# A change to a kernel

A Trainium2 kernel in Tile. Each change is traced through the code before it is run; then its result is given, and at the end why.

## The inputs

From the reference program:

~~~python
kernel_name = 'mk_xattn_seq_d1_seqx_r4_95ed9b'
~~~

The reference program's inputs, by name, type and shape:

~~~text
x: float32 [4, 512, 512]
ctx_2048: float32 [4, 512, 512]
mask_BxS2_bf1: bool [4, 512]
L0_xattn_ln1_w: float32 [512]
L0_xattn_ln1_b: float32 [512]
L0_xattn_q_w: float32 [512, 512]
L0_xattn_q_b: float32 [512]
L0_xattn_k_w: float32 [512, 512]
L0_xattn_k_b: float32 [512]
L0_xattn_v_w: float32 [512, 512]
L0_xattn_v_b: float32 [512]
L0_xattn_cproj_w: float32 [512, 512]
L0_xattn_cproj_b: float32 [512]
L0_xattn_ln2_w: float32 [512]
L0_xattn_ln2_b: float32 [512]
L0_xattn_fc_w: float32 [512, 2048]
L0_xattn_fc_b: float32 [2048]
L0_xattn_proj_w: float32 [2048, 512]
L0_xattn_proj_b: float32 [512]
~~~

## The kernel

This version passes the check below.

~~~python
from contextlib import ExitStack
import numpy as np
import concourse.bass as bass
import concourse.tile as tile
from concourse import mybir
from concourse.bass import ts
from concourse.masks import make_identity
from concourse._compat import with_exitstack
F32 = mybir.dt.float32
U8 = mybir.dt.uint8
AF = mybir.ActivationFunctionType
ALU = mybir.AluOpType
PSUM = bass.MemoryType.PSUM
FMAX = float(np.finfo(np.float32).max)
EPS = 1e-5
P = 128
B, L, D, H = 4, 512, 512, 16
HD = D // H
INNER = 4 * D
NT = L // P
ND = D // P
NG = ND
HG = H // NG
NF = INNER // P
NQ = 4
FQ = NF // NQ
NI = P // HD
NW = B * NG
SPLIT = 1
FIRST = 2
IN_G = (1, 3, 5, 7)
IN_XE = (25, 27, 29, 31)
BY_ACT = ((1, 1), (1, 2))
NORM_ACT = BY_ACT + ((2, 0), (2, 1))
MW = 8
WARM = 9
PW = 2 * NT * HG * HD
LN1W, LN1B, QB, KB, LN2W, LN2B, FCB = 0, 4, 8, 12, 16, 20, 24
NVEC = 24 + NF
@with_exitstack
def xattn_block(ctx: ExitStack, tc: tile.TileContext, x, encT, mask, q_w, k_w, v_w, c_w, fc_w, p_w, vecs, rows, out):
    nc = tc.nc
    scale = float(np.float32(1.0) / np.sqrt(HD).astype(np.float32))
    def pools(stack, **bufs):
        return [stack.enter_context(tc.tile_pool(name=n, bufs=k)) for n, k in bufs.items()]
    const, keep, hids, tiles, small = pools(ctx, const=1, keep=1, hids=6, tiles=4, small=4)
    dram = ctx.enter_context(tc.tile_pool(name="dram", bufs=1, space=bass.MemoryType.DRAM))
    att = ctx.enter_context(ExitStack())
    one, two, five = pools(att, one=1, two=2, five=5)
    banks = [ctx.enter_context(tc.tile_pool(name=n, bufs=4, space=PSUM)) for n in ("ps_acc", "ps_last")]
    ctx.enter_context(tc.manual_schedule())
    ident = const.tile([P, P], F32, tag="ident", name="ident")
    vec = const.tile([P, NVEC], F32, tag="vec", name="vec")
    row = const.tile([P, 3, D], F32, tag="row", name="row")
    m8 = one.tile([P, L], U8, tag="m8", name="m8")
    nhalf = const.tile([P, NT], F32, tag="nhalf", name="nhalf")
    qb = const.tile([P, NG], F32, tag="qb", name="qb")
    wc = one.tile([P, ND, D], F32, tag="wc", name="wc")
    xe = one.tile([P, NI * (PW + 2 * HD)], F32, tag="xe", name="xe")
    gt = const.tile([P, NI * (PW + 2 * HD)], F32, tag="gt", name="gt")
    eT, xT = (xe[:, i * ND * L : (i + 1) * ND * L].rearrange("p (d l) -> p d l", d=ND) for i in range(2))
    gT = [gt[:, i * FQ * L : (i + 1) * FQ * L].rearrange("p (k l) -> p k l", k=FQ) for i in range(2)]
    pbt = const.tile([P, NF * D], F32, tag="pbt", name="pbt")
    ptt = const.tile([P, 3 * (NF // 2) * (D // 2)], F32, tag="ptt", name="ptt")
    pb = pbt.rearrange("p (c i n) -> p c i n", c=NF // 2, i=2)
    pt = ptt.rearrange("p (s c n) -> p s c n", s=3, c=NF // 2)
    ys = const.tile([P, 3, 2, L // 2], F32, tag="ys", name="ys")
    wsum = const.tile([P, 2, 3, 2, P], F32, tag="wsum", name="wsum")
    def k_q(w, i):
        n = w % 4 * 2 + i
        return pbt[:, n * D : (n + 1) * D]
    def mlp_w(n):
        n = n % MW + MW
        return pbt[:, n * D : (n + 1) * D]
    def score_tile():
        n = count[2] % 6
        count[2] += 1
        n = n // 2 * 4 + n % 2
        return ptt[:, n * D : (n + 1) * D]
    def score_pair():
        n = (count[2] - 1) % 6 // 2 * 4
        return ptt[:, n * D : (n + 2) * D]
    def kqv_w(w, i):
        n = 4 * i + 2 + w % 2
        return ptt[:, n * D : (n + 1) * D].rearrange("p (d f) -> p d f", d=ND)
    S = {}
    count = [0, 0, 0, 0, 0, 0]
    Q = [nc.sync]
    def acc_tile(name):
        n = count[5]
        count[5] += len(banks) > 1
        return banks[n // 4 % len(banks)].tile([P, D], F32, tag="acc", name=name)
    def ln_stat(key, t, src):
        if t == 0:
            S["mv", key] = small.tile([P, NT, 2], F32, tag="mv", name=f"mv{key[0]}_{key[1]}")
        st = small.tile([P, 6], F32, tag="st", name=f"st{key[0]}_{key[1]}_{t}")
        nc.vector.bn_stats(st, src)
        nc.vector.bn_aggr(S["mv", key][:, t, :], st)
    def ln_rs(key):
        ve = small.tile([P, NT], F32, tag="ve", name=f"ve{key[0]}_{key[1]}")
        nc.gpsimd.tensor_scalar(ve, S["mv", key][:, :, 1], EPS, 1.0, ALU.add, ALU.mult)
        rs = small.tile([P, NT], F32, tag="rs", name=f"rs{key[0]}_{key[1]}")
        nc.gpsimd.tensor_tensor(rs, ve, nhalf, ALU.pow)
        S["rs", key] = rs
        if key in NORM_ACT:
            nm = small.tile([P, NT], F32, tag="nm", name=f"nm{key[0]}_{key[1]}")
            nc.gpsimd.tensor_tensor(nm, S["mv", key][:, :, 0], rs, ALU.mult)
            nc.gpsimd.tensor_scalar(nm, nm, -1.0, 0.0, ALU.mult, ALU.add)
            S["nm", key] = nm
    def ln_norm(key, t, dst, src):
        if key in NORM_ACT and (key != (2, 0) or t < 2):
            nc.scalar.activation(
                dst, src, AF.Identity, bias=S["nm", key][:, t : t + 1], scale=S["rs", key][:, t : t + 1]
            )
            return
        nc.vector.tensor_scalar(
            dst, src, S["mv", key][:, t, 0:1], S["rs", key][:, t : t + 1], ALU.subtract, ALU.mult
        )
    def ln_turn(key, d, xn, dst):
        w, bi = (LN1W, LN1B) if key[0] == 1 else (LN2W, LN2B)
        tp = acc_tile(f"tp{key[0]}_{key[1]}_{d}")
        for t in range(NT):
            nc.tensor.transpose(tp[:, ts(t, P)], xn[t][:, ts(d, P)], ident)
        wd, bd = vec[:, w + d : w + d + 1], vec[:, bi + d : bi + d + 1]
        if d in (1, 2) and key not in BY_ACT:
            nc.vector.tensor_scalar(dst[:, d, :], tp, wd, bd, ALU.mult, ALU.add)
        else:
            nc.scalar.activation(dst[:, d, :], tp, AF.Identity, bias=bd, scale=wd)
    def queue(b):
        return Q[0] if b else nc.sync
    def load_enc(b):
        for d in range(ND):
            queue(b).dma_start(out=eT[:, d, :], in_=encT[b, ts(d, P), :])
    def load_x(b):
        S["xn", b] = [tiles.tile([P, D], F32, tag="xn", name=f"xn1_{b}_{t}") for t in range(NT)]
        for t in range(NT):
            queue(b).dma_start(out=S["xn", b][t], in_=x[b, ts(t, P), :])
    def ln1(b, part):
        xn = S["xn", b]
        for t in range(NT):
            if part == 2:
                ln_norm((1, b), t, xn[t], xn[t])
            elif t // 2 == part:
                ln_stat((1, b), t, xn[t])
        if part == 1:
            ln_rs((1, b))
    def ln1_turn(b, d):
        ln_turn((1, b), d, S["xn", b], xT)
    def load_mask(b, queue):
        queue.dma_start(out=m8, in_=mask[b : b + 1, :].broadcast_to([P, L]))
    def make_mb(b):
        mb = one.tile([P, L], F32, tag="mb", name=f"mb_{b}")
        nc.vector.tensor_scalar(mb, m8, 0.0, FMAX, ALU.is_equal, ALU.mult)
        if b + 1 < B:
            load_mask(b + 1, nc.gpsimd)
        S["mb", b] = mb
    def load_w(w, queue=None, names=("wk", "wq", "wv")):
        if w >= NW:
            return
        g = w % NG
        for i, (n, src) in enumerate((("wk", k_w), ("wq", q_w), ("wv", v_w))):
            if n in names:
                S[n, w] = kqv_w(w, i)
                (queue or Q[0]).dma_start(out=S[n, w], in_=src[:, g, :, :])
    def prep_k(w):
        b, g = divmod(w, NG)
        kT = k_q(w, 0)
        acc = acc_tile(f"acck_{w}")
        for d in range(ND):
            nc.tensor.matmul(acc, S["wk", w][:, d, :], eT[:, d, :], start=(d == 0), stop=(d == ND - 1))
        load_w(w + 2, names=("wk",))
        nc.scalar.activation(kT, acc, AF.Identity, bias=vec[:, KB + g : KB + g + 1], scale=1.0)
        S["kT", w] = kT
    def prep_q(w):
        b, g = divmod(w, NG)
        qT = k_q(w, 1)
        acc = acc_tile(f"accq_{w}")
        for d in range(ND):
            nc.tensor.matmul(acc, S["wq", w][:, d, :], xT[:, d, :], start=(d == 0), stop=(d == ND - 1))
        load_w(w + 2, names=("wq",))
        nc.scalar.activation(qT, acc, AF.Identity, bias=qb[:, g : g + 1], scale=-scale)
        S["qT", w] = qT
    def prep_v(w):
        b = w // NG
        v = five.tile([P, NT, P], F32, tag="v", name=f"v_{w}")
        acc = acc_tile(f"accv_{w}")
        for t in range(NT):
            for d in range(ND):
                nc.tensor.matmul(
                    acc[:, ts(t, P)], eT[:, d, ts(t, P)], S["wv", w][:, d, :],
                    start=(d == 0), stop=(d == ND - 1),
                )
        load_w(w + 2, names=("wv",))
        nc.scalar.copy(v, acc.rearrange("p (t f) -> p t f", t=NT))
        S["v", w] = v
        if w:
            v_bias(w)
    def v_bias(w):
        v, bias = S["v", w], row[:, 2, ts(w % NG, P)]
        nc.gpsimd.tensor_tensor(v, v, bias[:, None, :].broadcast_to([P, NT, P]), ALU.add)
    def scores(w, qt):
        qT, kT = S["qT", w], S["kT", w]
        S["sc", w, qt] = [acc_tile(f"sc_{w}_{qt}_{h}") for h in range(HG)]
        for h in range(HG):
            r = slice(h * HD, (h + 1) * HD)
            nc.tensor.matmul(S["sc", w, qt][h], qT[r, ts(qt, P)], kT[r, :], start=True, stop=True)
    def soften(w, qt, *heads):
        for h in heads:
            s = score_tile()
            mn = small.tile([P, 1], F32, tag="mn", bufs=2 * HG, name=f"mn_{w}_{qt}_{h}")
            nc.vector.tensor_tensor_reduce(
                out=s, in0=S["sc", w, qt][h], in1=S["mb", w // NG], scale=1.0, scalar=FMAX,
                op0=ALU.add, op1=ALU.min, accum_out=mn,
            )
            nc.scalar.activation(s, s, AF.Exp, bias=mn, scale=-1.0, accum_out=S["sums", w][:, qt, h : h + 1])
            if h % 2:
                S["ps", w, qt, h // 2] = score_pair()
    def turn(w, qt, k):
        tb = S["tb", w, qt // 2]
        tv = tb[:, :, :PW].rearrange("p j (a t h q) -> p a h t j q", a=2, t=NT, h=HG)
        nc.vector.transpose(tv[:, qt % 2, 2 * k : 2 * k + 2], S["ps", w, qt, k])
    def block(w, half, fill):
        q0, q1 = 2 * half, 2 * half + 1
        if half == 0:
            S["sums", w] = small.tile([P, NT, HG], F32, tag="sums", name=f"sums_{w}")
        tb = S["tb", w, half] = two.tile([P, NI, PW + 2 * HD], F32, tag="tb", name=f"tb_{w}_{half}")
        scores(w, q0)
        scores(w, q1)
        soften(w, q0, 0, 1, 2, 3)
        soften(w, q1, 0, 1)
        turn(w, q0, 0)
        soften(w, q1, 2, 3)
        turn(w, q0, 1)
        fill(0)
        turn(w, q1, 0)
        rs = small.tile([P, 2, HG], F32, tag="rsum", name=f"rsum_{w}_{half}")
        nc.vector.reciprocal(rs, S["sums", w][:, 2 * half : 2 * half + 2, :])
        rr = one.tile([P, 2, HG, HD], F32, tag="rr", name=f"rr_{w}_{half}")
        nc.scalar.copy(rr, rs[:, :, :, None].broadcast_to([P, 2, HG, HD]))
        turn(w, q1, 1)
        nc.vector.transpose(
            tb[:, :, PW:].rearrange("p j (a q) -> p a j q", a=2), rr.rearrange("p a h d -> p (a h d)")
        )
        waiting.append((w, half))
        fill(1)
        exchange()
        fill(2)
    waiting, held = [], {}
    def target(w, half):
        pair = 2 * w + half
        return "gt" if pair in IN_G else "xe" if pair in IN_XE else "pT"
    def exchange():
        while waiting and target(*waiting[0]) not in held:
            w, half = waiting.pop(0)
            held[target(w, half)] = w, half
            copies(w, half)
    def copies(w, half):
        tb, to = S["tb", w, half], target(w, half)
        if to == "pT":
            pT = one.tile([P, NI, PW + 2 * HD], F32, tag="pT", name=f"pT_{w}_{half}")
        else:
            pT = (gt if to == "gt" else xe).rearrange("p (i n) -> p i n", i=NI)
        for i in range(NI):
            nc.gpsimd.tensor_copy(pT[ts(i, HD), i], tb[ts(i, HD), i])
        for d in range(1, NI):
            for i in (0, 2, 1, 3):
                j = (i + d) % NI
                q = nc.scalar if w == NW - 1 and half and i % 2 else nc.sync
                q.dma_start(out=pT[ts(j, HD), i], in_=tb[ts(i, HD), j])
        S["pT", w, half] = pT
    def attend(w, half):
        b, g = divmod(w, NG)
        if g == 0 and half == 0:
            S["oT", b] = one.tile([P, NG, L], F32, tag="oT", name=f"oT_{b}")
        v, pT = S["v", w], S["pT", w, half]
        av = acc_tile(f"av_{w}_{half}")
        o = S["oT", b][:, g, ts(half, 2 * P)]
        shape, kw = "p (a i q) -> p a i q", dict(a=2, i=NI)
        pv = pT[:, :, :PW].rearrange("p i (a t h q) -> p t h a i q", a=2, t=NT, h=HG)
        p = [[pv[:, t, h] for h in range(HG)] for t in range(NT)]
        r = pT[:, :, PW:].rearrange("p i (a q) -> p a i q", a=2)
        for t in range(NT):
            for h in range(HG):
                nc.tensor.matmul(
                    av[ts(h, HD), : 2 * P].rearrange(shape, **kw), v[:, t, ts(h, HD)], p[t][h],
                    start=(t == 0), stop=(t == NT - 1),
                )
        o, a = o.rearrange(shape, **kw), av[:, : 2 * P].rearrange(shape, **kw)
        nc.vector.tensor_tensor(o, a, r, ALU.mult)
        del held[target(w, half)]
        exchange()
    def add_row(h, i):
        nc.gpsimd.tensor_tensor(h, h, row[:, i, :], ALU.add)
    def stays(b, t):
        return b == 0 or b == SPLIT and t < 2
    def load_h(b, *ts_):
        if ("xa", b) not in S:
            S["xa", b] = dram.tile([L, D], F32, tag=f"xa{b}", name=f"xa{b}")
        for t in ts_:
            if b == B - 1:
                S["h", b, t] = k_q(t // 2, t % 2)
            else:
                pool, tag = (hids, "hid") if stays(b, t) else (tiles, "xn")
                S["h", b, t] = pool.tile([P, D], F32, tag=tag, name=f"h_{b}_{t}")
            Q[0].dma_start(out=S["h", b, t], in_=x[b, ts(t, P), :])
            if stays(b, t):
                S["hid", b, t] = S["h", b, t]
    def c_bias(b):
        for t in range(NT):
            add_row(S["h", b, t], 0)
    def cproj(b, t):
        h = S["h", b, t]
        acc = acc_tile(f"accc_{b}_{t}")
        for g in range(NG):
            nc.tensor.matmul(acc, S["oT", b][:, g, ts(t, P)], wc[:, g, :], start=(g == 0), stop=(g == NG - 1))
        nc.vector.tensor_tensor(h, acc, h, ALU.add)
        if not stays(b, t):
            (nc.sync if b == B - 1 else nc.gpsimd).dma_start(out=S["xa", b][ts(t, P), :], in_=h)
    def load_xn(b):
        for t in range(NT):
            S["h", b, t] = tiles.tile([P, D], F32, tag="xn", name=f"hn_{b}_{t}")
            Q[0].dma_start(out=S["h", b, t], in_=S["xa", b][ts(t, P), :])
    def load_hid(b, ts_):
        for t in ts_:
            if ("hid", b, t) not in S:
                S["hid", b, t] = hids.tile([P, D], F32, tag="hid", name=f"hid_{b}_{t}")
            Q[0].dma_start(out=S["hid", b, t], in_=S["xa", b][ts(t, P), :])
        for t in ts_:
            add_row(S["hid", b, t], 1)
    def stat2(b, t):
        ln_stat((2, b), t, S["h", b, t])
    def norm2(b, t):
        h = S["h", b, t]
        y = tiles.tile([P, D], F32, tag="xn", name=f"xn2_{b}_{t}") if stays(b, t) else h
        S.setdefault(("yn", b), {})[t] = y
        ln_norm((2, b), t, y, h)
    def proj_bias(b):
        for t in range(NT):
            if stays(b, t):
                add_row(S["hid", b, t], 1)
    def ln2_turn(b, d):
        if d == 0:
            S["yT", b] = keep.tile([P, ND, L], F32, tag="yT", name=f"yT_{b}")
        ln_turn((2, b), d, S["yn", b], S["yT", b])
    weights, products = [], []
    all_k = range(FQ)
    steps = [(n, 0, q, all_k) for n, q in (
        ("fc", 0), ("fc", 1), ("p", 0), ("fc", 2), ("p", 1), ("fc", 3), ("p", 2)
    )]
    steps += [
        ("fc", SPLIT, 0, (0, 1)), ("p", 0, 3, all_k), ("fc", SPLIT, 0, (2, 3)), ("fc", SPLIT, 1, all_k),
        ("p", SPLIT, 0, all_k), ("p", SPLIT, 1, all_k),
    ]
    for name, b, q, ks in steps:
        for n, k in enumerate(ks):
            last = len(products) + (n if name == "fc" else NT - 1)
            weights.append((name, b, q * FQ + k, last))
        products += [(name, b, q, k) for k in ks]
    weights += [("p", SPLIT, FIRST * FQ + k, None) for k in range(MW)]
    def load_mlp():
        while count[0] < len(weights) and (count[0] < MW or weights[count[0] - MW][3] < count[1]):
            name, b, f, _ = weights[count[0]]
            w = mlp_w(count[0])
            if name == "fc":
                w = w.rearrange("p (d f) -> p d f", d=ND)
            Q[0].dma_start(out=w, in_=fc_w[:, f, :, :] if name == "fc" else p_w[ts(f, P), :])
            S[name + "w", b, f] = w
            count[0] += 1
    NP = NF // 2
    HL = L // 2
    def sub(o, x0, x1, engine=None):
        (engine or nc.vector).tensor_tensor(o, x0, x1, ALU.subtract)
    def add(engine, o, x0, x1):
        engine.tensor_tensor(o, x0, x1, ALU.add)
    def a_sums(a11, a12, a21, a22, s1, s2, s3, s4, engine=None):
        add(engine or nc.vector, s1, a21, a22)
        sub(s3, a11, a21, engine)
        sub(s2, s1, a11, engine)
        sub(s4, a12, s2, engine)
    def b_sums(b11, b12, b21, b22, t1, t2, t3, t4):
        sub(t1, b12, b11)
        sub(t2, b22, t1)
        sub(t3, b22, b12)
        sub(t4, b21, t2)
    def y_blocks(b):
        return [S["yT", b][:, 2 * k : 2 * k + 2, j * HL : (j + 1) * HL] for k in range(2) for j in range(2)]
    def y_sums(b):
        y11, y12, y21, y22 = y_blocks(b)
        e = nc.vector if b > SPLIT else nc.gpsimd
        sub(ys[:, 0], y12, y11)
        sub(ys[:, 1], y22, ys[:, 0])
        sub(y12, y22, y12, e)
        sub(ys[:, 2], y21, ys[:, 1], e)
    def acc_half(name):
        return acc_tile(name).rearrange("p (i l) -> p i l", i=2)
    def fc_seven(b, c, g, a, s, half):
        y11, t3, y21, y22 = y_blocks(b)
        t1, t2, t4 = (ys[:, i] for i in range(3))
        s1, s2, s3, s4 = s
        q1, q26 = (acc_half(f"{n}_{b}_{c}") for n in ("q1", "q26"))
        q57, q34 = (half(f"{n}_{b}_{c}") for n in ("q57", "q34"))
        p1 = small.tile([P, HL], F32, tag="p1", bufs=1, name=f"p1_{b}_{c}")
        g = g.rearrange("p i (j l) -> p (i j) l", j=2)
        def product(o, x, y):
            for k in range(2):
                nc.tensor.matmul(o, x[:, k], y[:, k], start=(k == 0), stop=(k == 1))
        product(q1[:, 0], a[0][:, 0:2], y11)
        nc.scalar.copy(p1, q1[:, 0])
        product(q26[:, 0], a[0][:, 2:4], y21)
        product(q26[:, 1], s2, t2)
        add(nc.vector, g[:, 0:4:3], q26, p1[:, None, :].broadcast_to([P, 2, HL]))
        product(q57[:, 1], s3, t3)
        product(q57[:, 0], s1, t1)
        u2 = g[:, 3:4]
        add(nc.vector, g[:, 1:3], q57, u2.broadcast_to([P, 2, HL]))
        add(nc.vector, g[:, 3], q57[:, 0], g[:, 2])
        product(q34[:, 0], s4, y22)
        product(q34[:, 1], a[1][:, 2:4], t4)
        add(nc.vector, g[:, 1:3], q34, g[:, 1:3])
        for i in range(2):
            f = 2 * c + i
            h = g[:, 2 * i : 2 * i + 2]
            nc.scalar.activation(h, h, AF.Gelu_apprx_tanh, bias=vec[:, FCB + f : FCB + f + 1], scale=1.0)
    fc_pairs = [(0, c) for c in range(NP)] + [(SPLIT, c) for c in range(FIRST * FQ // 2)]
    def raw_pair(b, c):
        return [S["fcw", b, 2 * c + i] for i in range(2)]
    def fc_sums():
        while count[3] < len(fc_pairs) and count[3] < count[4] + 2:
            b, c = fc_pairs[count[3]]
            if ("fcw", b, 2 * c + 1) not in S:
                return
            x, y = raw_pair(b, c)
            s = wsum[:, count[3] % 2]
            a_sums(x[:, :2], x[:, 2:], y[:, :2], y[:, 2:], s[:, 0], s[:, 1], y[:, :2], s[:, 2], nc.gpsimd)
            S["ws", b, c] = s[:, 0], s[:, 1], y[:, :2], s[:, 2]
            count[3] += 1
    def fc_by_pair(b, c):
        q, k = divmod(2 * c, FQ)
        fc_seven(b, c, gT[q % 2][:, k : k + 2, :], raw_pair(b, c), S["ws", b, c], acc_half)
        count[1] += 2
        count[4] += 1
        load_mlp()
        fc_sums()
    def proj(b, q, t):
        acc = acc_tile(f"accp_{b}_{q}_{t}")
        for k in range(FQ):
            nc.tensor.matmul(
                acc, gT[q % 2][:, k, ts(t, P)], S["pw", b, q * FQ + k], start=(k == 0), stop=(k == FQ - 1)
            )
        h = S["hid", b, t]
        nc.vector.tensor_tensor(h, acc, h, ALU.add)
        if q == NQ - 1:
            (nc.gpsimd if b == 0 else nc.sync).dma_start(out=out[b, ts(t, P), :], in_=h)
        count[1] += 1
        load_mlp()
        fc_sums()
    wa = [gt[:, i * 2048 : i * 2048 + 1024].rearrange("p (i d f) -> p i d f", i=2, d=ND) for i in range(2)]
    ws = [gt[:, i * 2048 + 1024 : i * 2048 + 2048].rearrange("p (i k f) -> p i k f", i=4, k=2) for i in range(2)]
    def load_wa(c):
        for i in range(2):
            nc.sync.dma_start(out=wa[c % 2][:, i], in_=fc_w[:, 2 * c + i, :, :])
    def sum_wa(c):
        a = wa[c % 2]
        a_sums(a[:, 0, :2], a[:, 0, 2:], a[:, 1, :2], a[:, 1, 2:], *(ws[c % 2][:, i] for i in range(4)))
    def p_sums(c):
        c = slice(c, c + 2)
        b11, b12, b21, b22 = (pb[:, c, k, j * HL : (j + 1) * HL] for k in range(2) for j in range(2))
        b_sums(b11, b12, b21, b22, pt[:, 0, c], pt[:, 1, c], b12, pt[:, 2, c])
    def last_mlps():
        last, = pools(ctx, last=1)
        ps_last = banks.pop()
        assert count[5] % 8 < 4
        count[5] = 0
        ga = last.tile([P, NP, 2, L], F32, tag="ga", name="ga")
        gs = last.tile([P, 3, NP, HL], F32, tag="gs", name="gs")
        hl = last.tile([P, NT, D], F32, tag="hl", name="hl")
        for t in range(NT):
            S["hid", SPLIT + 1, t] = hl[:, t]
        p1p, u2p, u3p = (last.tile([P, 2, HL], F32, tag=n, name=n) for n in ("p1p", "u2p", "u3p"))
        p1s = last.tile([P, 2, P], F32, tag="p1s", name="p1s")
        tt = last.tile([P, 4, 3, NP // 2, P], F32, tag="tt", name="tt")
        w_more = wsum.rearrange("p a s k f -> p (a s k) f")
        x_more = [
            gt[:, n : n + NP // 2 * P].rearrange("p (c n) -> p c n", c=NP // 2) for n in (1024, 1536, 3072)
        ]
        def more(i):
            return [w_more[:, 4 * n : 4 * n + 4] if i == 4 else tt[:, i, n] for n in range(3)]
        def quarters(m):
            return [m[:, i * NP // 2 : (i + 1) * NP // 2, ts(j, P)] for i in range(2) for j in range(2)]
        def w_sums(i, w):
            w11, w12, w21, w22 = quarters(w)
            t1, t2, t4 = more(i)
            return [lambda o=o, x=x, y=y: sub(o, x, y) for o, x, y in (
                (t1, w12, w11), (t2, w22, t1), (w12, w22, w12), (t4, w21, t2)
            )]
        def x_sums(x, free):
            x11, x21, x12, x22 = quarters(x)
            s1, s2, s4 = free if isinstance(free, list) else quarters(free)[:3]
            add(nc.vector, s1, x21, x22)
            sub(s2, s1, x11)
            sub(x21, x11, x21)
            sub(s4, x12, s2, nc.gpsimd)
        def forty_nine(b, name, o, x, w, free, i):
            x11, s3, x12, x22 = quarters(x)
            s1, s2, s4 = free if isinstance(free, list) else quarters(free)[:3]
            w11, t3, w21, w22 = quarters(w)
            t1, t2, t4 = more(i)
            r1, r26 = (acc_tile(f"{n}{name}_{b}").rearrange("p (i n) -> p i n", i=4) for n in ("r1", "r26"))
            r57, r34 = (
                half_tile(f"{n}{name}_{b}").rearrange("p i (j n) -> p (i j) n", j=2) for n in ("r57", "r34")
            )
            o = o.rearrange("p t (j n) -> p (t j) n", j=2)
            p1 = p1s[:, i % 2]
            def product(r, x, w):
                for c in range(NP // 2):
                    nc.tensor.matmul(r, x[:, c], w[:, c], start=(c == 0), stop=(c == NP // 2 - 1))
            product(r1[:, 0], x11, w11)
            nc.scalar.copy(p1, r1[:, 0])
            product(r26[:, 0], x12, w21)
            product(r26[:, 1], s2, t2)
            add(nc.vector, o[:, 0:4:3], r26[:, :2], p1[:, None, :].broadcast_to([P, 2, P]))
            product(r57[:, 1], s3, t3)
            product(r57[:, 0], s1, t1)
            add(nc.vector, o[:, 1:3], r57[:, :2], o[:, 3:4].broadcast_to([P, 2, P]))
            add(nc.vector, o[:, 3], r57[:, 0], o[:, 2])
            product(r34[:, 0], s4, w22)
            product(r34[:, 1], x22, t4)
            add(nc.vector, o[:, 1:3], r34[:, :2], o[:, 1:3])
        def half_tile(name):
            return ps_last.tile([P, D], F32, tag="acc", name=name).rearrange("p (i l) -> p i l", i=2)
        def g_sums(c):
            c = slice(c, c + 2)
            a11, a12, a21, a22 = (ga[:, c, k, j * HL : (j + 1) * HL] for j in range(2) for k in range(2))
            a_sums(a11, a12, a21, a22, gs[:, 0, c], gs[:, 1, c], a21, gs[:, 2, c])
        def fc_pair(b, c, sums):
            sums()
            fc_seven(b, c, ga[:, c], [wa[c % 2][:, i] for i in range(2)],
                     [ws[c % 2][:, i] for i in range(4)], half_tile)
        def project(b, pairs, sums, turns, middle):
            g11, g12, g21, g22 = (ga[:, :, k, j * HL : (j + 1) * HL] for j in range(2) for k in range(2))
            b11, b12, b21, b22 = (pb[:, :, k, j * HL : (j + 1) * HL] for k in range(2) for j in range(2))
            t1, t2, t3, t4 = pt[:, 0], pt[:, 1], b12, pt[:, 2]
            s1, s2, s3, s4 = gs[:, 0], gs[:, 1], g21, gs[:, 2]
            def product(o, a, w, ts_=range(2)):
                for t in ts_:
                    for c in pairs:
                        nc.tensor.matmul(
                            o[:, t], a[:, c, ts(t, P)], w[:, c], start=(c == pairs[0]), stop=(c == pairs[-1])
                        )
            def hid(i, j, t):
                return S["hid", b, 2 * i + t][:, j * HL : (j + 1) * HL]
            def join(engine, i, j, src):
                for t in range(2):
                    add(engine, hid(i, j, t), src[:, t], hid(i, j, t))
            def store(i, j):
                for t in range(2):
                    nc.sync.dma_start(out=out[b, ts(2 * i + t, P), j * HL : (j + 1) * HL], in_=hid(i, j, t))
            q1 = acc_half(f"q1p_{b}")
            steps = [(t, c) for c_ in (pairs[:-1], pairs[-1:]) for t in range(2) for c in c_]
            for n, (t, c) in enumerate(steps):
                nc.tensor.matmul(
                    q1[:, t], g11[:, c, ts(t, P)], b11[:, c],
                    start=n == 0, stop=c == pairs[-1], skip_group_check=t > 0,
                )
            nc.scalar.copy(p1p, q1)
            sums()
            if b > SPLIT:
                if b == B - 1:
                    x_sums(g12, x_more)
                else:
                    split(4)
                x_sums(s4, g11)
                if b == B - 1:
                    forty_nine(b, "2", u3p, g12, b21, x_more, 4)
                    q2 = u3p
                else:
                    q2 = acc_half(f"q2p_{b}")
                    product(q2, g12, b21)
                turns()
                join(nc.gpsimd, 0, 0, p1p)
                join(nc.gpsimd if b == B - 1 else nc.vector, 0, 0, q2)
                store(0, 0)
                x_sums(s2, g12)
                if b < B - 1:
                    split(4)
                forty_nine(b, "3", u3p, s4, b22, g11, 0)
                join(nc.gpsimd, 0, 1, u3p)
                x_sums(s3, s4)
                forty_nine(b, "6", u2p, s2, t2, g12, 1)
                add(nc.vector, u2p, u2p, p1p)
                x_sums(s1, s2)
                forty_nine(b, "7", u3p, s3, t3, s4, 2)
                add(nc.vector, u3p, u3p, u2p)
                for i, j, src in ((0, 1, u2p), (1, 0, u3p), (1, 1, u3p)):
                    join(nc.gpsimd, i, j, src)
                forty_nine(b, "5", p1p, s1, t1, s2, 3)
                join(nc.vector, 0, 1, p1p)
                join(nc.vector, 1, 1, p1p)
            else:
                q2 = acc_half(f"q2p_{b}")
                product(q2, g12, b21)
                turns()
                q3 = half_tile(f"q3p_{b}")
                product(q3, s4, b22)
                join(nc.vector, 0, 0, q2)
                join(nc.gpsimd, 0, 0, p1p)
                store(0, 0)
                q6 = acc_half(f"q6p_{b}")
                product(q6, s2, t2)
                add(nc.vector, u2p, q6, p1p)
                join(nc.vector, 0, 1, q3)
                q7 = half_tile(f"q7p_{b}")
                product(q7, s3, t3)
                add(nc.vector, u3p, q7, u2p)
                for i, j, src in ((0, 1, u2p), (1, 0, u3p), (1, 1, u3p)):
                    join(nc.gpsimd, i, j, src)
                q5 = half_tile(f"q5p_{b}")
                product(q5, s1, t1)
                join(nc.vector, 0, 1, q5)
                join(nc.vector, 1, 1, q5)
            store(0, 1)
            store(1, 1)
            middle()
            q4 = half_tile(f"q4p_{b}"), acc_half(f"q4p_{b}")
            for t in range(2):
                product(q4[t], g22, t4, (t,))
                add(nc.vector, hid(1, 0, t), q4[t][:, t], hid(1, 0, t))
                nc.sync.dma_start(out=out[b, ts(2 + t, P), :HL], in_=hid(1, 0, t))
        half = FIRST * FQ // 2
        to_split = (
            w_sums(2, pb[:, :, 0, HL:]) + w_sums(3, pt[:, 0])
            + w_sums(0, pb[:, :, 1, HL:]) + w_sums(1, pt[:, 1]) + w_sums(4, pb[:, :, 1, :HL])
        )
        splits = {(B - 2, 1): 2, (B - 2, 3): 3, (B - 2, 5): 3, (B - 1, 1): 2, (B - 1, 3): 2}
        def split(n):
            for _ in range(n):
                to_split.pop(0)()
        for b, pairs, new in (
            (SPLIT, range(half, NP), range(half)), (SPLIT + 1, range(NP), ()), (SPLIT + 2, range(NP), ())
        ):
            for c in pairs:
                def sums(b=b, c=c):
                    if c + 1 < NP:
                        sum_wa(c + 1)
                    split(splits.get((b, c), 0))
                fc_pair(b, c, sums)
                if c + 2 < NP:
                    load_wa(c + 2)
                elif b + 1 < B:
                    load_wa(c + 2 - NP)
                if new:
                    n = (c - half + 2) % half
                    for i in range(2):
                        nc.sync.dma_start(out=pb[:, n, i, :], in_=p_w[ts(2 * n + i, P), :])
                if c % 2 == 0 and c != pairs[0]:
                    g_sums(c - 2)
                if b == B - 3 and c < NP - 1:
                    stat2(B - 1, c - pairs[0])
                if b == B - 2:
                    if c == 0:
                        stat2(b + 1, NT - 1)
                        ln_rs((2, b + 1))
                    for t in {4: (0,), 5: (1, 2), 7: (3,)}.get(c, ()):
                        norm2(b + 1, t)
            g_sums(NP - 2)
            def sums(b=b, new=new):
                for c in new[::2]:
                    p_sums(c)
                if b + 1 < B:
                    load_hid(b + 1, range(NT))
            def turns(b=b):
                if b + 1 < B:
                    run(turns2(b + 1))
                if b == SPLIT:
                    load_xn(B - 1)
            def middle(b=b):
                if b + 1 < B:
                    y_sums(b + 1)
                    sum_wa(0)
            project(b, pairs, sums, turns, middle)
    CHAIN, TURN = 3.4, 0.5
    def do(fn):
        return [(0.0, fn)]
    def A(w):
        if w >= NW:
            return []
        return [
            (CHAIN, lambda: prep_k(w)),
            (CHAIN, lambda: prep_q(w)),
            (CHAIN, lambda: prep_v(w)),
        ]
    def C(b):
        return [(CHAIN, lambda t=t: cproj(b, t)) for t in range(NT)]
    def turns1(b):
        return [(TURN, lambda d=d: ln1_turn(b, d)) for d in range(ND)]
    def turns2(b):
        return [(TURN, lambda d=d: ln2_turn(b, d)) for d in range(ND)]
    def FC(b, q):
        return [(2 * CHAIN * 7 / 8, lambda c=c: fc_by_pair(b, c)) for c in range(q * FQ // 2, (q + 1) * FQ // 2)]
    def PJ(b, q):
        return [(CHAIN, lambda t=t: proj(b, q, t)) for t in range(NT)]
    def inputs(b):
        ln = [(0.0, lambda part=part: ln1(b, part)) for part in range(3)]
        return do(lambda: load_x(b)), ln, turns1(b), do(lambda: load_enc(b))
    def run(work, budget=None):
        spent = 0.0
        while work and (budget is None or spent + work[0][0] / 2 <= budget):
            cost, fn = work.pop(0)
            fn()
            spent += cost
        return spent
    load_w(0, nc.sync, ("wk",))
    nc.scalar.dma_start(out=vec, in_=vecs)
    make_identity(nc, ident)
    nc.gpsimd.memset(nhalf, -0.5)
    load_enc(0)
    load_w(0, nc.sync, ("wv",))
    load_x(0)
    load_w(1, nc.sync, ("wk",))
    load_w(0, nc.sync, ("wq",))
    warm = acc_tile("warm")
    for _ in range(WARM):
        nc.tensor.matmul(warm[:, :P], ident, ident, start=True, stop=True)
    nc.sync.dma_start(out=row, in_=rows[None, :, :].broadcast_to([P, 3, D]))
    load_mask(0, nc.sync)
    load_w(1, nc.sync, ("wv", "wq"))
    for t in range(NT):
        nc.sync.dma_start(out=gt[:, ts(t, D)], in_=x[1, ts(t, P), :])
    load_mlp()
    for part in range(3):
        ln1(0, part)
    prep_k(0)
    prep_v(0)
    prep_k(1)
    run(turns1(0))
    load_h(0, *range(NT))
    nc.sync.dma_start(out=wc, in_=c_w)
    make_mb(0)
    nc.vector.tensor_scalar(qb, vec[:, QB : QB + NG], 0.0, -scale, ALU.add, ALU.mult)
    for t in range(NT):
        ln_stat((1, 1), t, gt[:, ts(t, D)])
    ln_rs((1, 1))
    prep_q(0)
    v_bias(0)
    def norm1(b, *ts_):
        for t in ts_:
            S["xn", b][t] = tiles.tile([P, D], F32, tag="xn", name=f"xn1_{b}_{t}")
            ln_norm((1, b), t, S["xn", b][t], gt[:, ts(t, D)])
    S["xn", 1] = [None] * NT
    x3 = turns1(1)
    mlp = []
    mlp += FC(0, 0) + FC(0, 1) + PJ(0, 0) + FC(0, 2) + PJ(0, 1) + FC(0, 3) + PJ(0, 2)
    mlp += FC(SPLIT, 0)[:1] + PJ(0, 3) + FC(SPLIT, 0)[1:] + FC(SPLIT, 1) + PJ(SPLIT, 0) + PJ(SPLIT, 1)
    def some(n):
        taken = []
        while n > 0:
            n -= 1 if mlp[0][0] == CHAIN else 2
            taken.append(mlp.pop(0))
        assert n == 0
        return taken
    def hid_(b, *ts_):
        return do(lambda: load_hid(b, ts_))
    def h_(b, *ts_):
        return do(lambda: load_h(b, *ts_))
    def cb(b):
        return do(lambda: c_bias(b))
    def pb_(b):
        return do(lambda: proj_bias(b))
    def rs(b):
        return do(lambda: ln_rs((2, b)))
    def stat(b, *ts_):
        return do(lambda: [stat2(b, t) for t in ts_])
    def norm(b, *ts_):
        return do(lambda: [norm2(b, t) for t in ts_])
    ahead, fills = {}, {}
    def put(p, *work, before=()):
        work = [item for part in work for item in part]
        ahead[p] = list(before)
        fills[p] = work
    k2, q2, v2 = A(2)
    k3, q3, v3 = A(3)
    k4, q4, v4 = A(4)
    k5, q5, v5 = A(5)
    k6, q6, v6 = A(6)
    put(0, [(CHAIN, lambda: prep_v(1)), v2, k2], do(lambda: norm1(1, *range(NT))))
    put(1, [k3, (0.0, lambda: prep_q(1)), (CHAIN, lambda: (prep_v(3), load_enc(1)))])
    put(2, [q2], [k4])
    put(3, [q3, v4])
    put(4, x3[:2], [k5], x3[2:])
    put(5, [v5, q4])
    put(6, [q5, k6])
    x1, x2, x3, x4 = inputs(2)
    k, q, v = A(7)
    c, t2 = C(0), turns2(0)
    put(7, [v6, q6], cb(0))
    put(8, x1, [k, q])
    put(9, [v], x4, x2[:2], do(lambda: attend(3, 1)), c[:1], x2[2:], stat(0, 0), c[1:2], stat(0, 1),
        c[2:3], stat(0, 2), x3, c[3:], stat(0, 3), rs(0))
    k, q, v = A(8)
    put(10, [k, v], norm(0, 0, 1, 2, 3), do(fc_sums), [q], t2, do(lambda: y_sums(0)))
    k, q, v = A(9)
    put(11, [k, v], some(2), pb_(0))
    x1, x2, x3, x4 = inputs(3)
    put(12, [q], some(2), x1)
    k, q, v = A(10)
    put(13, [k], some(2), [v], x2[:1])
    put(14, [q], some(2))
    put(15, some(2), x2[1:2], some(1), x2[2:], some(1))
    k, q, v = A(11)
    put(16, h_(1, 0, 1), [k, q], x3[:2], some(2), x3[2:3])
    put(17, [v], x3[3:], h_(1, 2, 3), x4, cb(1), C(1))
    k, q, v = A(12)
    put(18, [q], some(2), [k])
    put(19, some(2), [v])
    k, q, v = A(13)
    put(20, [k, q], stat(1, 0, 1, 2, 3), rs(1), some(2))
    put(21, [v], some(2))
    k, q, v = A(14)
    t2 = turns2(1)
    put(22, [k, q], norm(1, 0, 1), some(2), norm(1, 2, 3))
    put(23, some(1), [v], t2, pb_(1), some(1), h_(2, 2, 3, 0, 1))
    k, q, v = A(15)
    c = C(2)
    put(24, [k, q], cb(2), [v], do(lambda: y_sums(SPLIT)))
    put(25, c)
    put(26, some(4))
    put(27, some(3))
    put(28, some(3))
    put(29, some(4))
    put(30, hid_(1, 2, 3), some(3))
    put(31, some(3))
    due = {p: (p - 2,) for p in range(10, 2 * NW)}
    due |= {p: (p - 3,) for p in range(3, 9)} | {9: (6,)}
    for p in range(2 * NW):
        w, half = divmod(p, 2)
        if half == 0 and w and w % NG == 0:
            make_mb(w // NG)
        run(ahead[p])
        for pair in due.get(p, ()):
            attend(*divmod(pair, 2))
        def fill(n, work=fills[p]):
            if n or not work or work[0][0] <= CHAIN:
                run(work, CHAIN if n < 2 else None)
        block(w, half, fill)
    first_c = FIRST * FQ // 2
    load_h(B - 1, *range(NT))
    run(stat(2, 0, 1))
    attend(NW - 1, 0)
    run(some(1) + stat(2, 2, 3) + rs(2) + cb(B - 1) + norm(2, 0, 1) + some(1))
    load_wa(first_c)
    attend(NW - 1, 1)
    run(mlp + norm(2, 2, 3))
    p_sums(first_c)
    load_wa(first_c + 1)
    sum_wa(first_c)
    c = C(B - 1)
    run(c[:2])
    p_sums(first_c + 2)
    run(c[2:])
    att.close()
    last_mlps()
def kernel(**inputs):
    import concourse.bacc as bacc
    from concourse.bass_utils import run_bass_kernel_spmd
    a = {k.replace("L0_xattn_", ""): np.ascontiguousarray(v) for k, v in inputs.items()}
    def chunks(v):
        return v.reshape(-1, P).T
    def by_partition(w):
        return np.ascontiguousarray(w.reshape(-1, P, w.shape[1]).transpose(1, 0, 2))
    def by_chunk(w):
        return np.ascontiguousarray(w.reshape(-1, P, w.shape[1] // P, P).transpose(1, 2, 0, 3))
    arrays = {
        "x": a["x"],
        "encT": np.ascontiguousarray(a["ctx_2048"].transpose(0, 2, 1)),
        "mask": a["mask_BxS2_bf1"].view(np.uint8),
        "q_w": by_chunk(a["q_w"]),
        "k_w": by_chunk(a["k_w"]),
        "v_w": by_chunk(a["v_w"]),
        "c_w": by_partition(a["cproj_w"]),
        "fc_w": by_chunk(a["fc_w"]),
        "p_w": a["proj_w"],
        "vecs": np.ascontiguousarray(
            np.concatenate([chunks(a[n]) for n in ("ln1_w", "ln1_b", "q_b", "k_b", "ln2_w", "ln2_b", "fc_b")], axis=1)
        ),
        "rows": np.stack([a["cproj_b"], a["proj_b"], a["v_b"]]),
    }
    arrays = {f"{n}_dram": v for n, v in arrays.items()}
    nc = bacc.Bacc("TRN2", target_bir_lowering=False, num_devices=1, dynamic_dma_scratch_size=4096)
    args = [
        nc.dram_tensor(n, v.shape, mybir.dt.from_np(v.dtype), kind="ExternalInput").ap() for n, v in arrays.items()
    ]
    args.append(nc.dram_tensor("out_dram", (B, L, D), F32, kind="ExternalOutput").ap())
    with tile.TileContext(nc) as tc:
        xattn_block(tc, *args)
    r = run_bass_kernel_spmd(nc, [arrays], core_ids=[0])
    return r.results[0]["out_dram"]
~~~

## The check

Each version is built for the chip and then run in the instruction-level simulator with its race detector on. The run must end, and the outputs must be finite and agree with the reference within bounds. A version can fail by a data race, a semaphore race, a deadlock, NaN or inf, wrong values, a read of memory that it has not written, or a refusal by the build. The simulator fills memory that was never written with NaN and refuses most reads of bytes that still belong to an earlier tile. Tile gives a tile its slot at its first write; tiles of one tag take their slots in the order in which the code first writes them, while other ready work may be reordered; a deadlock over slots is found when the kernel is built. The race detector takes semaphore waits and drains, with what follows from them, as order. Queue order serves between TensorE's matmuls and transposes, except in the row-tile case below; on another engine it does not order a compute instruction's write after an earlier compute instruction's read, whatever the distance. It also counts as data races, when nothing orders them, two engines on one PSUM bank and 32-partition quadrant, reads included; two matmuls from different row tiles of one tiling mode into one bank and quadrant; and two Pool instructions in which different Q7 cores both read or both write the same 16 partitions, the cores being counted from each operand's start partition. A wait on an engine's compute instruction covers its earlier compute instructions. Most reads of SBUF or PSUM bytes last written under another tensor's name are refused, padding included.

## Change 1, to the kernel above

~~~diff
--- before.py
+++ after.py
@@ -83,7 +83,7 @@
     def kqv_w(w, i):
         n = 4 * i + 2 + w % 2
         return ptt[:, n * D : (n + 1) * D].rearrange("p (d f) -> p d f", d=ND)
-    S = {}
+    S = {"gelu": []}
     count = [0, 0, 0, 0, 0, 0]
     Q = [nc.sync]
     def acc_tile(name):
@@ -108,7 +108,7 @@
             nc.gpsimd.tensor_scalar(nm, nm, -1.0, 0.0, ALU.mult, ALU.add)
             S["nm", key] = nm
     def ln_norm(key, t, dst, src):
-        if key in NORM_ACT and (key != (2, 0) or t < 2):
+        if key in NORM_ACT:
             nc.scalar.activation(
                 dst, src, AF.Identity, bias=S["nm", key][:, t : t + 1], scale=S["rs", key][:, t : t + 1]
             )
@@ -174,11 +174,13 @@
     def prep_q(w):
         b, g = divmod(w, NG)
         qT = k_q(w, 1)
-        acc = acc_tile(f"accq_{w}")
-        for d in range(ND):
-            nc.tensor.matmul(acc, S["wq", w][:, d, :], xT[:, d, :], start=(d == 0), stop=(d == ND - 1))
+        parts = [slice(0, L)] if w else [slice(0, 2 * P), slice(2 * P, L)]
+        for c in parts:
+            acc = acc_tile(f"accq_{w}_{c.start}")[:, c]
+            for d in range(ND):
+                nc.tensor.matmul(acc, S["wq", w][:, d, :], xT[:, d, c], start=(d == 0), stop=(d == ND - 1))
+            nc.scalar.activation(qT[:, c], acc, AF.Identity, bias=qb[:, g : g + 1], scale=-scale)
         load_w(w + 2, names=("wq",))
-        nc.scalar.activation(qT, acc, AF.Identity, bias=qb[:, g : g + 1], scale=-scale)
         S["qT", w] = qT
     def prep_v(w):
         b = w // NG
@@ -229,8 +231,8 @@
         soften(w, q0, 0, 1, 2, 3)
         soften(w, q1, 0, 1)
         turn(w, q0, 0)
+        turn(w, q0, 1)
         soften(w, q1, 2, 3)
-        turn(w, q0, 1)
         fill(0)
         turn(w, q1, 0)
         rs = small.tile([P, 2, HG], F32, tag="rsum", name=f"rsum_{w}_{half}")
@@ -242,9 +244,14 @@
             tb[:, :, PW:].rearrange("p j (a q) -> p a j q", a=2), rr.rearrange("p a h d -> p (a h d)")
         )
         waiting.append((w, half))
+        last = w == NW - 1 and half
+        if last:
+            exchange()
         fill(1)
-        exchange()
+        if not last:
+            exchange()
         fill(2)
+        gelus()
     waiting, held = [], {}
     def target(w, half):
         pair = 2 * w + half
@@ -265,8 +272,7 @@
         for d in range(1, NI):
             for i in (0, 2, 1, 3):
                 j = (i + d) % NI
-                q = nc.scalar if w == NW - 1 and half and i % 2 else nc.sync
-                q.dma_start(out=pT[ts(j, HD), i], in_=tb[ts(i, HD), j])
+                nc.sync.dma_start(out=pT[ts(j, HD), i], in_=tb[ts(i, HD), j])
         S["pT", w, half] = pT
     def attend(w, half):
         b, g = divmod(w, NG)
@@ -393,7 +399,10 @@
         sub(ys[:, 2], y21, ys[:, 1], e)
     def acc_half(name):
         return acc_tile(name).rearrange("p (i l) -> p i l", i=2)
-    def fc_seven(b, c, g, a, s, half):
+    def gelus(q=None):
+        while S["gelu"] and q in (None, S["gelu"][0][0]):
+            S["gelu"].pop(0)[1]()
+    def fc_seven(b, c, g, a, s, half, q=None):
         y11, t3, y21, y22 = y_blocks(b)
         t1, t2, t4 = (ys[:, i] for i in range(3))
         s1, s2, s3, s4 = s
@@ -406,6 +415,7 @@
                 nc.tensor.matmul(o, x[:, k], y[:, k], start=(k == 0), stop=(k == 1))
         product(q1[:, 0], a[0][:, 0:2], y11)
         nc.scalar.copy(p1, q1[:, 0])
+        gelus()
         product(q26[:, 0], a[0][:, 2:4], y21)
         product(q26[:, 1], s2, t2)
         add(nc.vector, g[:, 0:4:3], q26, p1[:, None, :].broadcast_to([P, 2, HL]))
@@ -417,10 +427,14 @@
         product(q34[:, 0], s4, y22)
         product(q34[:, 1], a[1][:, 2:4], t4)
         add(nc.vector, g[:, 1:3], q34, g[:, 1:3])
-        for i in range(2):
-            f = 2 * c + i
-            h = g[:, 2 * i : 2 * i + 2]
-            nc.scalar.activation(h, h, AF.Gelu_apprx_tanh, bias=vec[:, FCB + f : FCB + f + 1], scale=1.0)
+        def gelu():
+            for i in range(2):
+                f = 2 * c + i
+                h = g[:, 2 * i : 2 * i + 2]
+                nc.scalar.activation(h, h, AF.Gelu_apprx_tanh, bias=vec[:, FCB + f : FCB + f + 1], scale=1.0)
+        S["gelu"].append((q, gelu))
+        if q is None:
+            gelus()
     fc_pairs = [(0, c) for c in range(NP)] + [(SPLIT, c) for c in range(FIRST * FQ // 2)]
     def raw_pair(b, c):
         return [S["fcw", b, 2 * c + i] for i in range(2)]
@@ -436,12 +450,13 @@
             count[3] += 1
     def fc_by_pair(b, c):
         q, k = divmod(2 * c, FQ)
-        fc_seven(b, c, gT[q % 2][:, k : k + 2, :], raw_pair(b, c), S["ws", b, c], acc_half)
+        fc_seven(b, c, gT[q % 2][:, k : k + 2, :], raw_pair(b, c), S["ws", b, c], acc_half, q % 2)
         count[1] += 2
         count[4] += 1
         load_mlp()
         fc_sums()
     def proj(b, q, t):
+        gelus(q % 2)
         acc = acc_tile(f"accp_{b}_{q}_{t}")
         for k in range(FQ):
             nc.tensor.matmul(
@@ -726,7 +741,6 @@
     load_w(1, nc.sync, ("wv", "wq"))
     for t in range(NT):
         nc.sync.dma_start(out=gt[:, ts(t, D)], in_=x[1, ts(t, P), :])
-    load_mlp()
     for part in range(3):
         ln1(0, part)
     prep_k(0)
@@ -735,6 +749,7 @@
     run(turns1(0))
     load_h(0, *range(NT))
     nc.sync.dma_start(out=wc, in_=c_w)
+    load_mlp()
     make_mb(0)
     nc.vector.tensor_scalar(qb, vec[:, QB : QB + NG], 0.0, -scale, ALU.add, ALU.mult)
     for t in range(NT):
@@ -786,15 +801,15 @@
     put(1, [k3, (0.0, lambda: prep_q(1)), (CHAIN, lambda: (prep_v(3), load_enc(1)))])
     put(2, [q2], [k4])
     put(3, [q3, v4])
-    put(4, x3[:2], [k5], x3[2:])
-    put(5, [v5, q4])
-    put(6, [q5, k6])
+    put(4, x3[:2], [k5], x3[2:], [q4])
+    put(5, [v5, q5])
+    put(6, [k6, q6])
     x1, x2, x3, x4 = inputs(2)
     k, q, v = A(7)
     c, t2 = C(0), turns2(0)
-    put(7, [v6, q6], cb(0))
-    put(8, x1, [k, q])
-    put(9, [v], x4, x2[:2], do(lambda: attend(3, 1)), c[:1], x2[2:], stat(0, 0), c[1:2], stat(0, 1),
+    put(7, [v6, k], cb(0))
+    put(8, x1, [q, v], x4)
+    put(9, c[:1], do(lambda: attend(3, 1)), c[1:2], stat(0, 0), x2[:2], x2[2:], stat(0, 1),
         c[2:3], stat(0, 2), x3, c[3:], stat(0, 3), rs(0))
     k, q, v = A(8)
     put(10, [k, v], norm(0, 0, 1, 2, 3), do(fc_sums), [q], t2, do(lambda: y_sums(0)))
@@ -822,8 +837,8 @@
     k, q, v = A(15)
     c = C(2)
     put(24, [k, q], cb(2), [v], do(lambda: y_sums(SPLIT)))
-    put(25, c)
-    put(26, some(4))
+    put(25, c[:3])
+    put(26, c[3:], some(2))
     put(27, some(3))
     put(28, some(3))
     put(29, some(4))
@@ -846,7 +861,7 @@
     load_h(B - 1, *range(NT))
     run(stat(2, 0, 1))
     attend(NW - 1, 0)
-    run(some(1) + stat(2, 2, 3) + rs(2) + cb(B - 1) + norm(2, 0, 1) + some(1))
+    run(some(2) + stat(2, 2, 3) + rs(2) + cb(B - 1) + norm(2, 0, 1) + some(2))
     load_wa(first_c)
     attend(NW - 1, 1)
     run(mlp + norm(2, 2, 3))
~~~

### Trace

1. Hunks in order.
- `S = {"gelu": []}` adds a pending list.
- `ln_norm` sends every t of key (2, 0) to ScalarE.
- `prep_q` uses two PSUM acc tiles for w = 0 and moves `load_w` after the activation.
- `block` moves `turn(w, q0, 1)` ahead of two softens, moves `exchange()` ahead of `fill(1)` for pair 31, and flushes gelus at its end.
- `copies` keeps all its DMAs on sync.
- `fc_seven` and `proj` defer the two gelu activations over gT.
- `load_mlp()` moves after the `wc` load.
- Puts 4 to 9 are regrouped (k, q and v preps, `load_enc(2)`, cproj of batch 0, LN of batch 2).
- `put(25, c[:3])` and `put(26, c[3:], some(2))` split cproj of batch 2.
- The tail takes `some(2)` twice.

2. Gelu deferral: can `proj` read gT before its gelu? `fc_seven` calls `gelus()` after its q1 copy, so at most one pair is pending. PJ(0,0) after FC(0,1) has parity 1 pending and reads gT[0], whose gelus are already emitted. PJ(0,1) has FC(0,2) pending (parity 0) and reads gT[1]. PJ(0,3) has FC(SPLIT,0)'s first pair pending (parity 0) and reads gT[1]. PJ(SPLIT,1) meets parity 1, and `gelus(q % 2)` flushes it. The closure binds `c` and `g` per call. In `last_mlps`, q is None and the flush is immediate. Closed.

3. ScalarE norm for (2, 0), t = 2 and 3: does `S["nm", key]` exist? `ln_rs` makes nm for every key in NORM_ACT, (2, 0) included, covering all NT columns, and `rs(0)` in put 9 precedes the norm in put 10. Closed.

4. `prep_q(0)`: each part writes 256 fp32 columns of its own tile, within one bank, with start and stop over d. The activation writes `qT[:, c]`, and both halves together cover 512 columns. `load_w(2)` overwrites the wq slot after both matmul groups. The extra tile moves count[5], on which `assert count[5] % 8 < 4` depends. Count: warm 1; LN turns 16 + 8; preps 48; scores 32·8 = 256; attends 32; cproj 16; FC pairs 12·4 = 48; proj 24. That is 449, remainder 1. Now it is 450, remainder 2. The assertion holds.

5. `block`: `turn(w, q0, 1)` needs `S["ps", w, q0, 1]`, set by head 3 of q0, which is already emitted. Eight score tiles rotate over six places. Heads 2 and 3 of q1 reuse the places of q0's pair 0, turned earlier. For pair 31 the target is xe, freed by `attend(14, 1)` (pair 29) at p = 31, so the early `exchange()` emits the copies after all turns of tb. Nothing wrong there.

6. Puts 4 to 9. q4 follows `x3[2:]`, so xT of batch 1 is complete. k7 in put 7 overwrites kT of w = 3 after the scores of p = 7 are emitted. v7 in put 8 needs v2's slot (five bufs); pairs 4 and 5 are attended at p = 7 and p = 8. `x4` loads eT for batch 2 after k7 and v7. In put 9 `c[:1]` reads oT columns 0 to 127, written by half-0 attends, and pair 6 is attended at p = 9 before the block. `c[2:3]` comes after `attend(3, 1)`. x2 follows x1 of put 8. These orders are sound.

7. `some(n)` assertions. Units left at put 26 are PJ(0,2) two at 1, FC 2, PJ(0,3) four at 1, FC 2, FC 2, FC 2, then eight at 1.
- Put 26 takes 1+1.
- Put 27 takes 2+1.
- Put 28 takes 1+1+1.
- Put 29 takes 2+2.
- Put 30 takes 2+1.
- Put 31 takes 1+1+1.
- The tail takes 2 and 2, which are PJ(SPLIT,1).

Every call reaches zero. The hid_1_2 and hid_1_3 slots need h_0_0 and h_0_1 finished, which PJ(0,3) does by put 28. `load_mlp()` still precedes the first `fc_sums` in put 10.

8. cproj of batch 2 across p = 25 and p = 26. Does any reader of oT_2 fall after oT_3 takes the slot? `S["oT", b] = one.tile([P, NG, L], F32, tag="oT", ...)` comes from pool `one`, bufs = 1. The creation test is `if g == 0 and half == 0`. With `due |= ...` leaving p ≥ 10 at `(p - 2,)`, p = 26 attends pair 24 = (12, 0), so b = 3, g = 0, half 0. That runs in the main loop before `block(w, half, fill)`. The first write of oT_3 is `nc.vector.tensor_tensor(o, a, r, ALU.mult)`.

The moved item `c[3:]` is `cproj(2, 3)`, which reads `S["oT", b][:, g, ts(t, P)]` of oT_2 as matmul operands. It sits in `fills[26]`, run by `fill(0)` or later inside block 26. It is not in `ahead[26]`. So its emission follows the oT_3 write.

9. Does this resolve itself? oT_2 cannot be released until the `cproj(2, 3)` matmuls have read it, and the oT_3 multiply needs that slot. The code is under `tc.manual_schedule()`, and the multiply precedes all softens of block 26 on VectorE, which is a strict FIFO by the Trainium skill's tensor engine page. On TensorE, `cproj(2, 3)` comes after eight score tiles of block 26. With eight acc slots, the eighth score tile needs the slot of `av_12_0`, which that same stuck multiply reads; the cproj tile comes after that. So VectorE waits for TensorE, and TensorE waits for VectorE.

Comparison with other batches: C(0) ends in put 9 while oT_1 is first written at p = 10; C(1) sits in put 17 while oT_2 starts at p = 18. Before the change C(2) ended in put 25, one block ahead of p = 26. Only the moved t = 3 crosses the boundary.

10. Remaining places: the tail's `load_wa(first_c)` comes after PJ(SPLIT,0) and all of PJ(SPLIT,1), so gt is free for it. Batch 3's cproj is the last user of oT_3. No second fault was found.

11. Weighing: the cycle over the single `oT` slot at p = 26 is certain on the written order, and it is met when slots are assigned at the build, before any value is computed. The forecast is a deadlock: the oT_3 write waits for a release that only the later `cproj(2, 3)` can give.

Verdict before the run: it deadlocks (chance of passing: 3 in 100).

### Result

The version deadlocked.

~~~text
DeadlockException: Deadlock detected!
Tile oT_3_3682 (needed by I-3700, InstTensorTensor from kernel.py::295) is waiting for a slot of tag 'oT' of pool 'one' (bufs=1); all of that tag's slots are held by oT_2_2622.
Tile sc_13_1_3_3714 (needed by I-3718, InstMatmult from kernel.py::208) is waiting for a slot of tag 'acc' of pool 'ps_last' (bufs=4); all of that tag's slots are held by av_12_0_3683, sc_13_1_0_3711, sc_13_1_1_3712, sc_13_1_2_3713.
If the tiles on a line above must be live at the same time, raise bufs= for their tag or give some of them another tag.
  line 908, in kernel: with tile.TileContext(nc) as tc:
~~~

## Trying a fix

Steps 8 and 9 found this: oT_3_3682 waits for oT_2_2622, still owed to `cproj(2, 3)` in `fills[26]`; sc_13_1_3_3714 waits behind av_12_0_3683. The repair emits `c[3:]` before `attend(12, 0)`; `before=` puts it in `ahead[26]`, run just ahead of that attend.

~~~diff
--- before.py
+++ after.py
@@ -839,5 +839,5 @@
     put(24, [k, q], cb(2), [v], do(lambda: y_sums(SPLIT)))
     put(25, c[:3])
-    put(26, c[3:], some(2))
+    put(26, some(2), before=c[3:])
     put(27, some(3))
     put(28, some(3))
~~~

`run(ahead[26])` now emits the last reader of oT_2 before the multiply that first writes oT_3. Pair 23, the last writer of oT_2, is attended at p = 25, so its data exists. The cproj tile needs an acc slot from block 25, whose softens are already emitted. Both `some(2)` and the tile total of 450 stay as they were. The remaining risk is a fault that the build's stop hid elsewhere in this large change. Chance of passing: 88 in 100.

The patched version passed the check.

The pass bears out that emitting the last reads of `oT_2` before the first write of `oT_3` removes this deadlock; the patched version was not run on a chip, and no run tested the other hunks alone. The patch cures the fault. It gives up the split: block 25 runs its third cproj in `fill(2)`, so `c[3:]` now follows directly, the emission order that `put(25, c)`, another place to mend, would give.

## Why change 1 failed

The rule is from the code and the message: with one slot, the old tile's last reader must not be queued behind work that needs the new tile's first write, and `manual_schedule()` keeps the written order. Before the change, `put(25, c)` protected these lines: it ended all reads of batch 2's attention output one block before the attend at p = 26 first wrote batch 3's.

On a chip. The build stops while the instructions are being ordered, so no program exists and nothing reaches a chip.

The trace in hindsight. Steps 8 and 9 decided it, and both hold.

Step 2 is false in three places, harmlessly. "PJ(0,0) after FC(0,1) has parity 1 pending": FC(0,1) ends in put 14, PJ(0,0) starts in put 15, and `gelus()` at the end of block 14 empties the list. "PJ(0,1) has FC(0,2) pending": FC(0,2) ends in put 18, PJ(0,1) starts in put 19. "PJ(SPLIT,1) meets parity 1": the last pair is in put 30 and PJ(SPLIT,1) runs in the tail, so the list is empty. The PJ(0,3) sentence holds only for t = 0, in put 27; t = 1 to 3 run in put 28 with the list empty.

The recounts of 449, 450 and the `some` units hold. The first result stopped at the build and tested nothing else; the patched version passed the check with the deferred gelus and the other hunks in it, all together.

To carry over. When a reader of a tile is moved to a later block under a manual schedule, find where the tile that takes its slot is first written; with bufs=1 that is the next tile of the tag. If the reader is now emitted after that write, check whether its queue also waits on that write, through PSUM slots as here or in any other way.
